# A change to a kernel

A Trainium2 kernel in raw Bass for eight cores. Each change is traced through the code before it is run; then its result is given, and at the end why.

## The inputs

From the reference program:

~~~python
kernel_name = 'mk_conv_seq_d1_conv_nchw256_4ce75c'
_drawn_inputs = setup_inputs
def setup_inputs(seed: int = 0):
    np.random.seed(seed)
    _w = jnp.asarray
    def _rec_inputs():
        import jax
        import jax.numpy as jnp
        _gk = jax.random.key(seed)
        x = -0.0002928 + 1 * jax.random.normal(jax.random.fold_in(_gk, 1), (4, 256, 64, 64), jnp.float32)
        return x
    x = _rec_inputs()
    def _L0_conv_setup():
        import jax, jax.numpy as jnp
        import numpy as np
        EPS = 1e-05
        key = jax.random.key(seed)
        ks = jax.random.split(key, 6)
        B, C, H, W = (4, 256, 64, 64)
        Cr = C // 4
        return {'x': jax.random.normal(ks[0], (B, C, H, W), dtype=jnp.float32), 'gamma': jax.random.normal(ks[1], (1,), dtype=jnp.float32), 'w1': jax.random.normal(ks[2], (Cr, C), dtype=jnp.float32) * 0.05, 'b1': jax.random.normal(ks[3], (Cr,), dtype=jnp.float32) * 0.05, 'w2': jax.random.normal(ks[4], (C, Cr), dtype=jnp.float32) * 0.05, 'b2': jax.random.normal(ks[5], (C,), dtype=jnp.float32) * 0.05}
    _L0_conv_all = _L0_conv_setup()
    _L0_conv_in = {k: v for k, v in _L0_conv_all.items() if k in ('gamma', 'w1', 'b1', 'w2', 'b2', )}
    del _L0_conv_all
    return {
        "x": x,
        "L0_conv_gamma": _L0_conv_in["gamma"],
        "L0_conv_w1": _L0_conv_in["w1"],
        "L0_conv_b1": _L0_conv_in["b1"],
        "L0_conv_w2": _L0_conv_in["w2"],
        "L0_conv_b2": _L0_conv_in["b2"],
    }
def setup_inputs(seed=0):
    import zlib
    import numpy as np
    out = dict(_drawn_inputs(seed))
    spreads = {}
    factors = {'L0_conv_w1': 3.122}
    for name, (base, spread) in spreads.items():
        noise = np.random.default_rng([zlib.crc32(name.encode()), seed]).standard_normal(out[name].shape)
        drawn = base * np.exp(spread * noise) if base else spread * noise
        out[name] = jnp.asarray(drawn.astype(out[name].dtype))
    for name, factor in factors.items():
        out[name] = (out[name] * factor).astype(out[name].dtype)
    return out
~~~

## The kernel

This version passes the check below. Parts that the changes do not touch are left out, as marked.

~~~python
import math
from collections import namedtuple
from contextlib import ExitStack
import numpy as np
import concourse.bass as bass
from concourse import mybir
F32 = mybir.dt.float32
F16 = mybir.dt.float16
I32 = mybir.dt.int32
ALU = mybir.AluOpType
ACT = mybir.ActivationFunctionType
AX = mybir.AxisListType
CORES = 8
P = 128
BLK = 512
TPB = BLK // P
RING = 4
EXPONENTS = 2
LAG = 4
# ... lines 20 to 22 left out
XS = 6
# ... lines 24 to 28 left out
GROUP = 2
PAIR_TILES = 2
def block_order(NB):
    QB = NB // 2
    columns = [b for i in range(QB) for b in (i, QB + i)]
    return [columns[1], columns[0]] + columns[2:]
def tile_order(NB, NT, CH, slots):
    QB, QT = NB // 2, NT // 2
    tiles, accs = [], []
# ... lines 38 to 42 left out
    def add(kind, row, blk, t, pv=False, first=False, last=False, kept=(), taken=(), pair=None):
        nonlocal v, o
        other = kind == "other"
        k = len(tiles)
        bank = k % RING if own0 is None else (k - own0) % (RING - 1)
        tiles.append(Tile(k, kind, row, blk, t, v if pv else None, len(accs) if pv else None, first, last,
                          o if other else None, kept, taken, pair, bank, holds.get(bank)))
# ... lines 50 to 63 stand in the diff
                later = sorted({c // PAIR_TILES for c in inside if c >= (g + 1) * GROUP})
                kept = list(zip(later, sorted(free.pop() for _ in later)))
                unit.update({(g * GROUP + t, pair): slot for pair, slot in kept})
                add("other", QT + g * GROUP + t, blk, t, blk < QB, t == 0, t == GROUP - 1, kept=tuple(kept), taken=taken)
            if blk < QB:
# ... lines 69 to 94 left out
def attention_gate_kernel(nc, xt, xq, gamma, w1t, b1, w2t, b2, out):
    NB, _, _, C = xt.shape
    N = NB * BLK
    NT = N // P
    QB, QT = NB // 2, NT // 2
    NQ = N // 2
    R = w1t.shape[1]
    CH = C // P
    assert CH == 2 and NB == 8 and GROUP == 2
    KEEP_SLOTS = 32
    KEEP_COLS = PAIR_TILES * P
    tiles, accs = tile_order(NB, NT, CH, KEEP_SLOTS)
    prepared = block_order(NB)
# ... lines 108 to 114 stand in the diff
    OTHERS = len(others)
    PER_GROUP = GROUP * NB
    GROUPS = OTHERS // PER_GROUP
    OWN0 = TILES - QB * TPB
# ... lines 119 to 125 stand in the diff
    z_copy, z_prior, newest = {}, {}, {}
    for tile in by_v:
        if tile.v >= len(by_v) - Z_LATE:
            continue
# ... lines 130 to 134 left out
    with ExitStack() as ctx:
        def sb(name, shape, dt):
            return ctx.enter_context(nc.sbuf_tensor(name, shape, dt))
        def sem(name):
            return ctx.enter_context(nc.semaphore(name))
        xh = sb("xh", [P, NT, CH, P], F16)
        xl = sb("xl", [P, NT, CH, P], F16)
        xTh = sb("xTh", [P, NT, C], F16)
        xTl = sb("xTl", [P, NT, C], F16)
        store = sb("store", [P, EXP_SLOTS, BLK], F32)
        x_in = store[:, 0:NB * TPB * C // BLK, :].rearrange("p s n -> p (s n)").rearrange("p (i t c) -> p i t c", i=NB, t=TPB)
        y = store[:, 0:QB * CH, :].rearrange("p (j k) n -> p j k n", j=QB)
        wh = store[:, QB * CH:QB * CH + N // (2 * BLK), :].rearrange("p s n -> p (s n)").bitcast(F16)
# ... lines 148 to 153 stand in the diff
        keep = sb("keep", [P, KEEP_SLOTS, KEEP_COLS], F32)
        xTn = keep[:, 0:TURN_SLOTS * TPB * C // KEEP_COLS, :].rearrange("p s n -> p (s n)").rearrange(
            "p (u t c) -> p u t c", u=TURN_SLOTS, t=TPB)
        s_mem = keep[:, 0:2 * TPB * BLK // KEEP_COLS, :].rearrange("p s n -> p (s n)").rearrange(
            "p (u t n) -> p u t n", u=2, t=TPB)
        t_ring = sb("t_ring", [P, EXPONENTS, BLK], F32)
# ... lines 160 to 166 stand in the diff
        ones = sb("ones", [P, 1], F32)
        ones16 = sb("ones16", [P, 1], F16)
        zones = sb("zones", [P, 1], F32)
        zones16 = sb("zones16", [P, 1], F16)
        stats = sb("stats", [P, NT, 6], F32)
        mv = sb("mv", [P, NT, 2], F32)
        ve = sb("ve", [P, NT], F32)
        half = sb("half", [P, NT], F32)
        r0 = sb("r0", [P, NT], F32)
        r1 = sb("r1", [P, NT], F32)
# ... lines 177 to 183 stand in the diff
        vmin = sb("vmin", [P, 1], F32)
        low = sb("low", [1, 1], F32)
        flag = sb("flag", [1, 1], I32)
        smax = sb("smax", [P, NB], F32)
        srow = sb("srow", [P, NT], F32)
# ... lines 189 to 195 left out
        x_row = sb("x_row", [1, CH, C], F32)
# ... lines 197 to 213 left out
        ps = ctx.enter_context(nc.psum_tensor("ps", [P, 8, BLK], F32))
        ACC = RING
        SIDE = RING - 1
        SUM_BANK, MIN_BANK = 7, 6
# ... lines 218 to 223 left out
        x_ld = [sem(f"x_ld{i}") for i in range(NB)]
        par_in = sem("par_in")
        consts = sem("consts")
        par_done = sem("par_done")
        st_done = sem("st_done")
        ag_done = sem("ag_done")
# ... lines 230 to 238 stand in the diff
        xrow_done = sem("xrow_done")
        xh_done = sem("xh_done")
        xl_done = sem("xl_done")
        xh_across = [sem(f"xh_across{i}") for i in range(2, NB)]
        xl_across = [sem(f"xl_across{i}") for i in range(2, NB)]
# ... lines 244 to 249 stand in the diff
        fchain = sem("fchain")
        flag_done = sem("flag_done")
# ... lines 252 to 257 stand in the diff
        mx_tokens = sem("mx_tokens")
        mx_free = sem("mx_free")
        shifts_final = sem("shifts_final")
        s_ready = sem("s_ready")
# ... lines 262 to 293 left out
        y_ld = [sem(f"y_ld{j}") for j in range(QB)]
        y_done = sem("y_done")
# ... lines 296 to 308 stand in the diff
            for s, value in waits:
                eng.wait_ge(s, value)
            eng.sem_inc(passed, 1)
# ... lines 312 to 316 left out
        def cols(blk):
            return slice(blk * BLK, (blk + 1) * BLK)
        def channels(x, k, row, n):
            return x[:, row:row + n, k, :]
        def wide(frm):
            return frm.rearrange("p (t j) -> p t j", j=P)
        @block.sync
        def _(sp):
            for i, b in enumerate(prepared):
                sp.dma_start(x_in[:, i], xt[b]).then_inc(x_ld[i], 16)
            sp.dma_start(w1T[:], w1t.rearrange("(k p) r -> p k r", p=P)).then_inc(par_in, 16)
            sp.dma_start(w2T[:], w2t).then_inc(par_in, 16)
            sp.dma_start(b1c[:], b1.rearrange("(r a) -> r a", a=1)).then_inc(par_in, 16)
# ... lines 330 to 341 stand in the diff
            wait_apart(sp, (w_done, OTHERS))
            for j in range(QB):
                sp.dma_start(y[:, j], xq[j]).then_inc(y_ld[j], 16)
            for j in range(QB):
                for k in range(CH):
                    wait_apart(sp, (y_done, j * CH + k + 1))
                    sp.dma_start(out[j][:, k], y[:, j, k]).then_inc(y_out, 16)
            sp.wait_ge(y_out, 16 * CH * QB)
        @block.gpsimd
        def _(pool):
            nc.gpsimd.memset(identf[:], 0.0).then_inc(consts, 1)
# ... lines 353 to 357 left out
            pool.wait_ge(consts, 6)
            nc.gpsimd.affine_select(out=identf[:], in_=identf[:], compare_op=ALU.not_equal, fill=1.0, base=0,
# ... lines 360 to 369 stand in the diff
            def add_sums(tile):
                v = tile.v
                prior = (z_zero, 1) if z_prior[v] is None else added(z_prior[v])
                wait_apart(pool, (e_done, v + 1), prior)
                nc.gpsimd.dma_start(zsum[:, z_copy[v], cols(tile.blk)], e_ring[:, v % E_SLOTS, :], accum_op=ALU.add
                                    ).then_inc(z_added[v % E_SLOTS], 16)
            nc.gpsimd.memset(zsum[:], 0.0).then_inc(z_zero, 1)
            power(0)
# ... lines 378 to 398 stand in the diff
                                                scale=rs[:, n:n + 1])
                last.then_inc(norm_act, 1)
# ... lines 401 to 428 stand in the diff
                if not tile.kept:
                    return
                act.wait_ge(s_ready, tile.k + 1)
# ... lines 432 to 437 left out
                nc.scalar.copy(to, frm).then_inc(copy_done, 1)
            def row_exps(tile):
                g = tile.o // PER_GROUP
                act.wait_ge(s_ready, tile.k + 1)
# ... lines 442 to 445 left out
                elif tile.o < PER_GROUP:
                    act.wait_ge(*normalised(tile.o // 2))
# ... lines 448 to 450 left out
                nc.scalar.activation(store[:, tile.o % EXP_SLOTS, :], ps[:, tile.bank, :], ACT.Exp,
                                     bias=nbias[:, n:n + 1], scale=float(2.0 ** (-2 * XS)),
                                     accum_out=z_part[:, g % 2, tile.t, tile.blk:tile.blk + 1]).then_inc(row_exp, 1)
            def keep_scores(tile):
                act.wait_ge(s_ready, tile.k + 1)
                act.wait_ge(sub_done, tile.v + 1)
                if tile.pair is not None:
                    nc.scalar.copy(s_mem[:, tile.pair % 2, tile.t, :], ps[:, tile.bank, :]).then_inc(copy_done, 1)
                elif tile.t < TPB - 1:
                    later = slice((tile.t + 1) * P, BLK)
                    nc.scalar.copy(s_mem[:, tile.blk % 2, tile.t, later], ps[:, tile.bank, later]).then_inc(copy_done, 1)
            def exps(v):
# ... lines 463 to 465 left out
                nc.scalar.activation(eh_ring[:, v % RING, :], t_ring[:, v % EXPONENTS, :], ACT.Exp).then_inc(eh_done, 1)
# ... lines 467 to 469 left out
                nc.scalar.activation(e_ring[:, v % E_SLOTS, :], t_ring[:, v % EXPONENTS, :], ACT.Exp).then_inc(e_done, 1)
# ... lines 471 to 477 stand in the diff
                    exps(tile.v)
# ... lines 479 to 486 stand in the diff
                    act.wait_ge(wcol_ps, 1)
                    nc.scalar.copy(w_pair[:, :, 0], ps[:, SIDE, W_COL:W_COL + NT]).then_inc(wh_done, 1)
            act.wait_ge(zb_done, QB)
            act.wait_ge(el_done, by_v[-1].v + 1)
            nc.scalar.copy(z_wide, ps[:, side_bank(QB - 1), :]).then_inc(zw_done, 1)
# ... lines 492 to 499 left out
        def _(dve):
            count = [0]
            def chained(ins):
                count[0] += 1
                ins.then_inc(dchain, 1)
                dve.wait_ge(dchain, count[0])
            def statistics(i):
                dve.wait_ge(x_ld[i], 16)
                for t in range(TPB):
                    last = nc.vector.bn_stats(stats[:, i * TPB + t, :], x_in[:, i, t, :])
                last.then_inc(st_done, 1)
            def variances(i):
                dve.wait_ge(st_done, i + 1)
                for t in range(i * TPB, (i + 1) * TPB):
# ... lines 514 to 526 stand in the diff
                chained(nc.vector.tensor_tensor(rs[:, s], r3[:, s], r0[:, s], ALU.mult))
            def tokens(to, i):
                for t in range(TPB):
                    n = i * TPB + t
                    last = nc.vector.tensor_scalar(to[:, t, :], x_in[:, i, t, :], mv[:, n, 0:1], rs[:, n:n + 1],
# ... lines 532 to 570 stand in the diff
            dve.wait_ge(vminT, 1)
# ... lines 572 to 585 stand in the diff
                        dve.wait_ge(mx_xh, i)
                    tokens(searched, i).then_inc(mx_norm, 1)
                    dve.wait_ge(mx_norm, i + 1)
# ... lines 589 to 605 stand in the diff
                nc.vector.tensor_scalar(nbias[:], srow[:], -2.0 ** (-2 * XS), ES * math.log(2.0), ALU.mult, ALU.add
                                        ).then_inc(mx_chain, 1)
                nc.vector.tensor_scalar(scol[:], srow[:], 2.0 ** (-2 * XS), -ES * math.log(2.0), ALU.mult, ALU.add
# ... lines 609 to 622 stand in the diff
                                               shift[:, cols(tile.blk)], ALU.mult, ALU.subtract).then_inc(sub_done, 1)
            def low_part(v):
# ... lines 625 to 627 left out
                nc.vector.tensor_tensor(el_ring[:, v % RING, :], e_ring[:, v % E_SLOTS, :], eh_ring[:, v % RING, :],
                                        ALU.subtract).then_inc(el_done, 1)
            def add_context(tile):
                n, bank = tile.acc, acc_bank(tile.acc)
                dve.wait_ge(pv_done, tile.v + 1)
                to = cacc[:, :, cols(tile.blk)]
                if n < QB:
                    nc.vector.tensor_copy(to, ps[:, bank:bank + CH, :]).then_inc(acc_done, 1)
                else:
                    dve.wait_ge(acc_done, n)
                    nc.vector.tensor_tensor(to, to, ps[:, bank:bank + CH, :], ALU.add).then_inc(acc_done, 1)
            def row_sums(g):
                dve.wait_ge(row_exp, (g + 1) * PER_GROUP)
                nc.vector.tensor_reduce(z_row[:, g % 2, :], z_part[:, g % 2], AX.X, ALU.add).then_inc(zrow_done, 1)
# ... lines 642 to 644 left out
            def add_weight(tile):
# ... lines 646 to 650 left out
                if g == 0 and tile.t == 0:
                    nc.vector.tensor_scalar(to, frm, rz_row[:, 0, 0:1], None, ALU.mult).then_inc(w_done, 1)
# ... lines 653 to 660 left out
            def own_sums(i):
# ... lines 662 to 664 left out
                nc.vector.tensor_scalar(rz_pair[:, 0, :], rz[:], float(2.0 ** (ZS - Z_DOWN)), None, ALU.mult).then_inc(rchain, 1)
                dve.wait_ge(rchain, 3 * i + 2)
                nc.vector.scalar_tensor_tensor(rz_pair[:, 1, :], rz[:], float(2.0 ** (ZS - Z_DOWN)), rz_pair[:, 0, :],
                                               ALU.mult, ALU.subtract).then_inc(rchain, 1)
# ... lines 669 to 687 left out
            def last_context():
                dve.wait_ge(pv_done, by_v[-1].v + 1)
                for k in range(CH):
                    nc.vector.scalar_tensor_tensor(t_ring[:, k, :], ps[:, acc_bank(len(accs) - 1) + k, :], float(2.0 ** -(XS + ZS)),
                                                   z_wide, ALU.mult, ALU.mult,
                                                   accum_out=csum[:, k, QB:QB + 1]).then_inc(cn_done, 1)
# ... lines 694 to 701 stand in the diff
                after = k - LAG - OWN0
# ... lines 703 to 706 left out
                if waiting is not None:
                    low_part(waiting)
# ... lines 709 to 714 stand in the diff
                if 0 <= w - W_LAG < OTHERS:
                    add_weight(others[w - W_LAG])
                if w % PER_GROUP == 0 and 1 <= w // PER_GROUP <= GROUPS:
                    row_sums(w // PER_GROUP - 1)
                if 0 <= k - 1 - (OWN0 - 2 * NB) < NB:
# ... lines 720 to 724 left out
                if k == OWN0 + TPB + CH:
                    dve.wait_ge(o_ps, 1)
                    nc.vector.tensor_reduce(osum[:], ps[:, SIDE, 0:2 * CH].rearrange("p (k a) -> p k a", k=CH),
                                            AX.X, ALU.add).then_inc(gchain, 1)
# ... lines 729 to 741 left out
            nc.vector.tensor_reduce(ctot[:], csum[:, :, 0:QB], AX.X, ALU.add).then_inc(gchain, 1)
            dve.wait_ge(gchain, 3)
            nc.vector.tensor_tensor(pool_in[:], ctot[:], base[:], ALU.add).then_inc(pin_done, 1)
# ... lines 745 to 747 left out
            nc.vector.tensor_tensor(to, to, t_ring[:], ALU.add).then_inc(cn_last, 1)
            dve.wait_ge(ez_done, CH)
            nc.vector.tensor_scalar(ez1[:], ez[:], 1.0, None, ALU.add).then_inc(gchain, 1)
# ... lines 751 to 754 left out
            nc.vector.tensor_scalar(gcw[:], cw[:], gam[:], None, ALU.mult).then_inc(gchain, 1)
            dve.wait_ge(gchain, 6)
            for j in range(QB):
# ... lines 758 to 760 left out
                for k in range(CH):
                    nc.vector.scalar_tensor_tensor(y[:, j, k, :], cacc[:, k, cols(j)], gcw[:, k:k + 1], y[:, j, k, :],
                                                   ALU.mult, ALU.add).then_inc(y_done, 1)
        @block.tensor
        def _(pe):
            def sums_x(i):
                pe.wait_ge(x_ld[i], 16)
                for t in range(0, TPB, CH):
# ... lines 769 to 786 stand in the diff
                    pe.wait_ge(copy_done, keeping[before.k] + 1)
                if before.kind == "direct":
# ... lines 789 to 806 stand in the diff
                slot = tile.bank
                if tile.kind == "other":
                    kept = [keep[:, unit, :] for _, unit in tile.taken]
                    copies = sum(1 for at in keeping if at < tile.k - tile.o % PER_GROUP)
                else:
                    kept = [s_mem[:, tile.blk % 2, u, :] for u in range(tile.t if tile.pair is None else 0)]
                    copies = copies_by(tile) - (tile.t < TPB - 1)
                new = len(kept) * P
                if new < BLK:
                    for k in range(CH):
                        for a, c in ((xh, xh), (xh, xl), (xl, xh)):
                            last = nc.tensor.matmul(wide(ps[:, slot, new:]), a[:, tile.row, k, :],
                                                    channels(c, k, tile.blk * TPB + len(kept), TPB - len(kept)),
                                                    start=(k == 0 and a is xh and c is xh), stop=(k == CH - 1 and a is xl))
                if kept:
                    pe.wait_ge(copy_done, copies)
                for i, scored in enumerate(kept):
                    last = nc.tensor.transpose(ps[:, slot, i * P:(i + 1) * P], scored[:, tile.t * P:(tile.t + 1) * P], identf[:])
                last.then_inc(s_ready, 1)
            def flipped(tile):
# ... lines 827 to 831 left out
                last.then_inc(s_ready, 1)
            def context(tile):
                bank = acc_bank(tile.acc)
                pe.wait_ge(el_done, tile.v + 1)
                if tile.first and tile.acc >= 2:
# ... lines 837 to 843 stand in the diff
                    for a, c in ((xTh, eh_ring), (xTl, eh_ring), (xTh, el_ring)):
                        last = nc.tensor.matmul(ps[:, bank + k, :], a[:, tile.row, k * P:(k + 1) * P], c[:, tile.v % RING, :],
                                                start=(tile.first and a is xTh and c is eh_ring),
                                                stop=(tile.last and c is el_ring))
# ... lines 848 to 875 left out
            def weight_columns():
                pe.wait_ge(wl_cast, NB)
                pe.wait_ge(sub_done, tiles[OWN0 - 1].v + 1)
# ... lines 879 to 883 left out
            def other_sums(k, part):
                pe.wait_ge(wp_done, 1)
                o = 2 * k
                for t in range(part * QT, (part + 1) * QT):
                    nc.tensor.matmul(ps[:, SIDE, o:o + 2], xTh[:, t, k * P:(k + 1) * P], w_pair[:, t, :],
                                     start=(t == 0), stop=False)
                    nc.tensor.matmul(ps[:, SIDE, o:o + 1], xTl[:, t, k * P:(k + 1) * P], w_pair[:, t, 0:1],
                                     start=False, stop=(t == NT - 1))
            def token_sums():
                for k in range(CH):
                    for t in range(CH):
                        last = nc.tensor.matmul(ps[:, SIDE, 2 * CH + k:2 * CH + k + 1], x_row[0:1, t, k * P:(k + 1) * P],
# ... lines 896 to 915 stand in the diff
                    for k in range(CH):
                        for t in range(TPB):
                            last = nc.tensor.transpose(ps[:, ACC + k, t * P:(t + 1) * P], searched[:, t, k * P:(k + 1) * P],
# ... lines 919 to 952 stand in the diff
                if OWN0 + TPB <= k < OWN0 + TPB + CH:
# ... lines 954 to 976 left out
def kernel(x, L0_conv_gamma, L0_conv_w1, L0_conv_b1, L0_conv_w2, L0_conv_b2):
# ... lines 978 to 980 left out
    B, C, H, W = x.shape
    N = H * W
    NB, QB, CH = N // BLK, N // BLK // 2, C // P
# ... lines 984 to 991 left out
    for core in range(CORES):
# ... lines 993 to 1006 left out
~~~

## The check

Each version is built for the chip and then run in the instruction-level simulator with its race detector on. The run must end, and the outputs must be finite and agree with the reference within bounds. A version can fail by a data race, a semaphore race, a deadlock, NaN or inf, wrong values, a read of memory that it has not written, or a refusal by the build. The simulator fills memory that was never written with NaN and refuses most reads of bytes that still belong to an earlier tile. The race detector takes semaphore waits and drains, with what follows from them, as order. Queue order serves between TensorE's matmuls and transposes, except in the row-tile case below; on another engine it does not order a compute instruction's write after an earlier compute instruction's read, whatever the distance. It also counts as data races, when nothing orders them, two engines on one PSUM bank and 32-partition quadrant, reads included; two matmuls from different row tiles of one tiling mode into one bank and quadrant; and two Pool instructions in which different Q7 cores both read or both write the same 16 partitions, the cores being counted from each operand's start partition. A wait on an engine's compute instruction covers its earlier compute instructions. Most reads of SBUF or PSUM bytes last written under another tensor's name are refused, padding included.

## Change 1, to the kernel above

~~~diff
--- before.py
+++ after.py
@@ -50,14 +50,9 @@
         holds[bank] = tiles[-1]
         v += pv
         o += other
-    def turn(b):
-        for k in range(CH):
-            add("turn", b, None, k)
-    prepared = block_order(NB)
-    turn(prepared[0])
-    turn(prepared[1])
+    columns = [b for i in range(QB) for b in (i, QB + i)]
     for g in range((NT - QT) // GROUP):
-        for q, blk in enumerate(b for i in range(QB) for b in (i, QB + i)):
+        for blk in columns if g else block_order(NB):
             inside = [c for c in range((blk - QB) * TPB, (blk - QB + 1) * TPB) if c >= 0]
             for t in range(GROUP):
                 taken = tuple((c, unit[c, g]) for c in inside if c < g * GROUP)
@@ -108,7 +103,6 @@
     place = {b: idx for idx, b in enumerate(prepared)}
     TILES = len(tiles)
     by_v = [tile for tile in tiles if tile.v is not None]
-    turns = [tile for tile in tiles if tile.kind == "turn"]
     others = [tile for tile in tiles if tile.o is not None]
     ends = {tile.k: tile for tile in by_v if tile.last}
     keeping = {tile.k: n for n, tile in enumerate(tile for tile in tiles if tile.kept)}
@@ -119,7 +113,7 @@
     OWN_ACC0 = len(accs) - QB
     PAIR0 = others[-1].k + 1
     PAIRS = (OWN0 - PAIR0) // (2 * TPB)
-    TURNED = 2 * CH
+    BY_ACT = 3
     EXP_SLOTS = PER_GROUP + 2
     W_LAG = PER_GROUP + 1
     Z_LATE = 2
@@ -148,6 +142,8 @@
         wl = store[:, QB * CH + N // (2 * BLK):QB * CH + N // BLK, :].rearrange("p s n -> p (s n)").bitcast(F16)
         cacc = sb("cacc", [P, CH, NQ], F32)
         weight = sb("weight", [P, N], F32)
+        s_wide = weight[:, 0:QB * BLK // 2].bitcast(F16).rearrange("p (i t j) -> p i t j", i=QB, t=TPB)
+        found = cacc[:].rearrange("p k n -> p (k n)").bitcast(F16).rearrange("p (t k j) -> p t k j", t=NT, k=CH)
         zsum = sb("zsum", [P, Z_COPIES, NQ], F32)
         shift = sb("shift", [P, NQ], F16)
         TURN_SLOTS = 3
@@ -160,7 +156,6 @@
         e_ring = sb("e_ring", [P, E_SLOTS, BLK], F32)
         eh_ring = sb("eh_ring", [P, RING, BLK], F16)
         el_ring = sb("el_ring", [P, RING, BLK], F16)
-        s_wide = eh_ring[:].rearrange("p i (t j) -> p i t j", t=TPB)
         searched = e_ring[:, 0:TPB * C // BLK, :].rearrange("p s n -> p (s n)").rearrange("p (t c) -> p t c", t=TPB)
         identf = sb("identf", [P, P], F32)
         identh = sb("identh", [P, P], F16)
@@ -177,7 +172,8 @@
         r2 = sb("r2", [P, NT], F32)
         r3 = sb("r3", [P, NT], F32)
         rs = sb("rs", [P, NT], F32)
-        offset = sb("offset", [P, 2 * TPB], F32)
+        offset = sb("offset", [P, BY_ACT * TPB], F32)
+        negm = sb("negm", [P, TPB], F32)
         d1 = sb("d1", [P, NT], F32)
         scol = sb("scol", [P, NT], F32)
         nbias = sb("nbias", [P, NT], F32)
@@ -230,9 +226,12 @@
         ve_done = sem("ve_done")
         pow_done = sem("pow_done")
         rs_done = sem("rs_done")
+        rs_pool = sem("rs_pool")
+        pchain = sem("pchain")
         norm_act = sem("norm_act")
         norm_done = sem("norm_done")
-        xTh_done = sem("xTh_done")
+        xTh_act = sem("xTh_act")
+        xTh_pool = sem("xTh_pool")
         xTl_done = sem("xTl_done")
         xs_ps = sem("xs_ps")
         xsum_done = sem("xsum_done")
@@ -244,6 +243,8 @@
         dchain = sem("dchain")
         wide_done = sem("wide_done")
         turned_ps = sem("turned_ps")
+        wide_ps = sem("wide_ps")
+        shift_across = [sem(f"shift_across{i}") for i in range(1, QB)]
         shift_done = sem("shift_done")
         vmin_done = sem("vmin_done")
         vminT = sem("vminT")
@@ -252,6 +253,7 @@
         mx_s = sem("mx_s")
         mx_done = sem("mx_done")
         mx_chain = sem("mx_chain")
+        mx_roots = sem("mx_roots")
         mx_norm = sem("mx_norm")
         mx_turn = sem("mx_turn")
         mx_xh = sem("mx_xh")
@@ -296,13 +298,19 @@
         cn_last = sem("cn_last")
         y_out = sem("y_out")
         block = ctx.enter_context(nc.Block())
+        CHUNKS = [0, 1, 2, 4, 6, 8]
+        ACT_CASTS = BY_ACT + 1
         def prepares(tile):
             if tile.o is None or tile.o >= PER_GROUP or tile.t != GROUP - 1:
                 return 0
-            i = tile.o // GROUP + 4
-            return i if i < NB else 0
+            i = tile.o // GROUP + BY_ACT
+            return i if BY_ACT < i < NB else 0
         def normalised(i):
-            return (norm_act, i + 1) if i < 2 else (norm_done, i - 1)
+            return (norm_act, i + 1) if i < BY_ACT else (norm_done, i - BY_ACT + 1)
+        def cast(i):
+            return (xTh_act, i + 1) if i < ACT_CASTS else (xTh_pool, i - ACT_CASTS + 1)
+        def chunk(n):
+            return slice(CHUNKS[n] * TPB, CHUNKS[n + 1] * TPB)
         def added(v):
             return z_added[v % E_SLOTS], 16 * (v // E_SLOTS + 1)
         def wait_apart(eng, *waits):
@@ -330,12 +338,15 @@
             with nc.allow_non_contiguous_dma(reason="a few hundred bytes"):
                 sp.dma_start(b2c[:], b2.rearrange("(k p) -> p k", p=P)).then_inc(par_in, 16)
             sp.dma_start(gam[:], gamma.rearrange("(a g) -> a g", a=1).broadcast_to([P, 1])).then_inc(par_in, 16)
-            wait_apart(sp, (shifts_final, 1))
             for i in range(2, NB):
                 n = prepared[i] * TPB
-                wait_apart(sp, (xTh_done, i + 1))
+                wait_apart(sp, cast(i))
                 sp.dma_start_transpose(xh[:, n:n + TPB].rearrange("p t k j -> p (t k) j"),
                                        xTh[:, n:n + TPB, :].rearrange("p t c -> p (t c)")).then_inc(xh_across[i - 2], 16)
+                if i - 1 < QB:
+                    wait_apart(sp, (wide_done, i))
+                    sp.dma_start_transpose(shift[:, cols(i - 1)].rearrange("p (t j) -> p t j", t=TPB),
+                                           s_wide[:, i - 1].rearrange("p t j -> p (t j)")).then_inc(shift_across[i - 2], 16)
                 wait_apart(sp, (xTl_done, i + 1))
                 sp.dma_start_transpose(xl[:, n:n + TPB].rearrange("p t k j -> p (t k) j"),
                                        xTl[:, n:n + TPB, :].rearrange("p t c -> p (t c)")).then_inc(xl_across[i - 2], 16)
@@ -360,10 +371,27 @@
                                     pattern=[[-1, P]], channel_multiplier=1).then_inc(consts, 1)
             def power(n):
                 pool.wait_ge(ve_done, n + 1)
-                s = slice(2 * n * TPB, 2 * (n + 1) * TPB)
+                s = chunk(n)
                 nc.gpsimd.tensor_tensor(r0[:, s], ve[:, s], half[:, s], ALU.pow).then_inc(pow_done, 1)
+            def roots(n):
+                s, one = chunk(n), slice(CHUNKS[n] * TPB, (CHUNKS[n] + 1) * TPB)
+                pool.wait_ge(pow_done, n + 1)
+                nc.gpsimd.tensor_tensor(r1[:, s], r0[:, s], r0[:, s], ALU.mult).then_inc(pchain, 1)
+                nc.gpsimd.tensor_scalar(negm[:], mv[:, one, 0], -1.0, None, ALU.mult).then_inc(pchain, 1)
+                pool.wait_ge(pchain, 1)
+                nc.gpsimd.tensor_tensor(r2[:, s], r1[:, s], ve[:, s], ALU.mult).then_inc(pchain, 1)
+                pool.wait_ge(pchain, 3)
+                nc.gpsimd.tensor_scalar(r3[:, s], r2[:, s], -0.5 * 2 ** XS, 1.5 * 2 ** XS, ALU.mult, ALU.add).then_inc(pchain, 1)
+                pool.wait_ge(pchain, 4)
+                nc.gpsimd.tensor_tensor(rs[:, s], r3[:, s], r0[:, s], ALU.mult).then_inc(pchain, 1)
+                pool.wait_ge(pchain, 5)
+                nc.gpsimd.tensor_tensor(offset[:, one], negm[:], rs[:, one], ALU.mult).then_inc(rs_pool, 1)
+            def high_transposed(i):
+                wait_apart(pool, normalised(i))
+                n = prepared[i] * TPB
+                nc.gpsimd.tensor_copy(xTh[:, n:n + TPB, :], xTn[:, i % TURN_SLOTS]).then_inc(xTh_pool, 1)
             def low_transposed(i):
-                wait_apart(pool, (xTh_done, i + 1))
+                wait_apart(pool, cast(i))
                 n = prepared[i] * TPB
                 nc.gpsimd.tensor_tensor(xTl[:, n:n + TPB, :], xTn[:, i % TURN_SLOTS], xTh[:, n:n + TPB, :], ALU.subtract
                                         ).then_inc(xTl_done, 1)
@@ -378,21 +406,25 @@
             power(1)
             low_transposed(0)
             power(2)
+            roots(2)
+            low_transposed(1)
             power(3)
-            low_transposed(1)
             low_transposed(2)
+            power(4)
             low_transposed(3)
-            for tile in tiles[TURNED:]:
+            for tile in tiles:
                 if tile.v in z_copy:
                     add_sums(tile)
                 if prepares(tile):
+                    if prepares(tile) >= ACT_CASTS:
+                        high_transposed(prepares(tile))
                     low_transposed(prepares(tile))
         @block.scalar
         def _(act):
             act.wait_ge(consts, 7)
             nc.scalar.copy(identh[:], identf[:]).then_inc(par_done, 1)
             def normalise(i):
-                act.wait_ge(rs_done, 1)
+                act.wait_ge(*((rs_done, i + 1) if i < 2 else (rs_pool, 1)))
                 for t in range(TPB):
                     n = i * TPB + t
                     last = nc.scalar.activation(xTn[:, i, t, :], x_in[:, i, t, :], ACT.Identity, bias=offset[:, n:n + 1],
@@ -401,28 +433,31 @@
             def high_transposed(i):
                 act.wait_ge(*normalised(i))
                 n = prepared[i] * TPB
-                nc.scalar.copy(xTh[:, n:n + TPB, :], xTn[:, i % TURN_SLOTS]).then_inc(xTh_done, 1)
-            def high(tile):
-                act.wait_ge(s_ready, tile.k + 1)
-                nc.scalar.copy(channels(xh, tile.t, tile.row * TPB, TPB), wide(ps[:, tile.bank, :])).then_inc(xh_done, 1)
-            def shifts(i):
-                act.wait_ge(turned_ps, i + 1)
-                nc.scalar.copy(shift[:, cols(i)], ps[:, ACC + i, :]).then_inc(shift_done, 1)
-            for i in range(2):
-                normalise(i)
-            for tile in tiles[:TURNED]:
-                if tile.t == 0:
-                    high_transposed(place[tile.row])
-                high(tile)
+                nc.scalar.copy(xTh[:, n:n + TPB, :], xTn[:, i % TURN_SLOTS]).then_inc(xTh_act, 1)
+            def high(i):
+                act.wait_ge(turned_ps, 2 * i + 1)
+                for k in range(CH):
+                    nc.scalar.copy(channels(xh, k, prepared[i] * TPB, TPB), wide(ps[:, ACC + k, :])).then_inc(xh_done, 1)
+            def low(i):
+                act.wait_ge(turned_ps, 2 * i + 2)
+                for k in range(CH):
+                    nc.scalar.copy(channels(xl, k, prepared[i] * TPB, TPB), wide(ps[:, ACC + k, :])).then_inc(xl_done, 1)
+            def row_of_x():
+                act.wait_ge(xs_ps, 1)
+                nc.scalar.copy(x_row[:], ps[0:1, SUM_BANK, :].rearrange("p (t c) -> p t c", t=CH)).then_inc(xrow_done, 1)
+            normalise(0)
+            high_transposed(0)
+            high(0)
+            normalise(1)
+            high_transposed(1)
+            low(0)
+            high(1)
+            normalise(2)
             high_transposed(2)
-            high_transposed(3)
+            low(1)
             act.wait_ge(par_in, 16 * 5)
             nc.scalar.mul(nb2[:], b2c[:], -1.0).then_inc(par_done, 1)
-            act.wait_ge(xs_ps, 1)
-            nc.scalar.copy(x_row[:], ps[0:1, SUM_BANK, :].rearrange("p (t c) -> p t c", t=CH)).then_inc(xrow_done, 1)
             act.wait_ge(shifts_final, 1)
-            for i in range(QB):
-                shifts(i)
             def keep_rows(tile):
                 if tile.o == PER_GROUP:
                     act.wait_ge(xTl_done, NB)
@@ -471,7 +506,10 @@
             def high_weight(j):
                 act.wait_ge(w_done, OTHERS)
                 nc.scalar.copy(wh[:, cols(j)], weight[:, cols(j)]).then_inc(wh_cast, 1)
-            for tile in tiles[TURNED:]:
+            for tile in tiles:
+                if tile.k == 1:
+                    act.wait_ge(wide_ps, 1)
+                    nc.scalar.copy(shift[:, cols(0)], ps[:, ACC, :]).then_inc(shift_done, 1)
                 if tile.kind == "direct":
                     keep_scores(tile)
                 if tile.v is not None:
@@ -479,8 +517,12 @@
                 if tile.kind == "other":
                     row_exps(tile)
                     keep_rows(tile)
-                    if prepares(tile):
+                    if tile.o == 1:
+                        high_transposed(BY_ACT)
+                    if BY_ACT < prepares(tile) < ACT_CASTS:
                         high_transposed(prepares(tile))
+                    if tile.o == PER_GROUP // 2 - 1:
+                        row_of_x()
                 if 0 <= tile.k - (OWN0 - 2 * NB) < NB:
                     high_weight(tile.k - (OWN0 - 2 * NB))
                 if tile.k == OWN0 + 2:
@@ -514,13 +556,13 @@
                     last = nc.vector.bn_aggr(mv[:, t, :], stats[:, t, :])
                 last.then_inc(ag_done, 1)
             def guarded(n):
-                dve.wait_ge(ag_done, 2 * (n + 1))
-                s = slice(2 * n * TPB, 2 * (n + 1) * TPB)
+                dve.wait_ge(ag_done, CHUNKS[n + 1])
+                s = chunk(n)
                 nc.vector.tensor_scalar(ve[:, s], mv[:, s, 1], EPS, None, ALU.add).then_inc(ve_done, 1)
-            def inverse_roots(i, j):
-                s = slice(i * TPB, j * TPB)
-                dve.wait_ge(pow_done, j // 2)
-                dve.wait_ge(ve_done, j // 2)
+            def inverse_roots(n, chained):
+                s = chunk(n)
+                dve.wait_ge(pow_done, n + 1)
+                dve.wait_ge(ve_done, n + 1)
                 chained(nc.vector.tensor_tensor(r1[:, s], r0[:, s], r0[:, s], ALU.mult))
                 chained(nc.vector.tensor_tensor(r2[:, s], r1[:, s], ve[:, s], ALU.mult))
                 chained(nc.vector.tensor_scalar(r3[:, s], r2[:, s], -0.5 * 2 ** XS, 1.5 * 2 ** XS, ALU.mult, ALU.add))
@@ -532,39 +574,32 @@
                                                    ALU.subtract, ALU.mult)
                 return last
             def normalise(i):
-                if i >= TURN_SLOTS:
-                    before = i - TURN_SLOTS
-                    dve.wait_ge(xTl_done, before + 1)
-                    if before < 2:
-                        dve.wait_ge(s_ready, turns[before * CH + CH - 1].k + 1)
+                dve.wait_ge(xTl_done, i - TURN_SLOTS + 1)
                 tokens(xTn[:, i % TURN_SLOTS], i).then_inc(norm_done, 1)
-            def low_channels(tile):
-                dve.wait_ge(xh_done, place[tile.row] * CH + tile.t + 1)
-                nc.vector.tensor_tensor(channels(xl, tile.t, tile.row * TPB, TPB), wide(ps[:, tile.bank, :]),
-                                        channels(xh, tile.t, tile.row * TPB, TPB), ALU.subtract).then_inc(xl_done, 1)
             dve.wait_ge(consts, 7)
-            for i in range(2):
+            def scales(n):
+                inverse_roots(n, chained)
+                s = chunk(n)
+                nc.vector.scalar_tensor_tensor(offset[:, s], mv[:, s, 0], -1.0, rs[:, s], ALU.mult, ALU.mult
+                                               ).then_inc(rs_done, 1)
+            for i in range(NB):
                 statistics(i)
-            for i in range(2):
-                variances(i)
-            guarded(0)
-            for i in range(2, NB):
-                statistics(i)
+                if i < 2:
+                    variances(i)
+                    guarded(i)
+                    if i == 0:
+                        scales(0)
+                    continue
                 if i == 2:
-                    inverse_roots(0, 2)
-                    s = slice(0, 2 * TPB)
-                    nc.vector.scalar_tensor_tensor(offset[:, s], mv[:, s, 0], -1.0, rs[:, s], ALU.mult, ALU.mult
-                                                   ).then_inc(rs_done, 1)
-                else:
+                    scales(1)
+                    continue
+                if i % 2:
                     variances(i - 1)
-                    if i % 2 == 0:
-                        guarded(i // 2 - 1)
-            variances(NB - 1)
-            guarded(NB // 2 - 1)
+                    variances(i)
+                    guarded((i + 1) // 2)
+            dve.wait_ge(ag_done, NB)
             nc.vector.tensor_reduce(vmin[:], mv[:, :, 1], AX.X, ALU.min).then_inc(vmin_done, 1)
-            for tile in tiles[:TURNED]:
-                low_channels(tile)
-            dve.wait_ge(ve_done, NB // 2)
+            dve.wait_ge(ve_done, len(CHUNKS) - 1)
             chained(nc.vector.reciprocal(d1[:], ve[:]))
             nc.vector.tensor_scalar(nbias[:], d1[:], C * EPS, ES * math.log(2.0) - C, ALU.mult, ALU.add)
             nc.vector.tensor_scalar(scol[:], d1[:], -C * EPS, C - ES * math.log(2.0), ALU.mult, ALU.add)
@@ -572,14 +607,19 @@
             nc.vector.tensor_reduce(low[:], ps[0:1, MIN_BANK, 0:P], AX.X, ALU.min).then_inc(fchain, 1)
             dve.wait_ge(fchain, 1)
             nc.vector.tensor_scalar(flag[:], low[:], VAR_SAFE, None, ALU.is_lt).then_inc(flag_done, 1)
-            inverse_roots(2, NB)
-            normalise(2)
-            normalise(3)
             wait_apart(dve, (flag_done, 1))
             search = dve.alloc_register("search_dve")
             dve.reg_load(search, flag[0:1, 0:1])
             with dve.If_ne(search, 0):
                 dve.wait_ge(dchain, count[0])
+                dve.wait_ge(rs_pool, 1)
+                again = [0]
+                def chained_here(ins):
+                    again[0] += 1
+                    ins.then_inc(mx_roots, 1)
+                    dve.wait_ge(mx_roots, again[0])
+                for n in range(3, len(CHUNKS) - 1):
+                    inverse_roots(n, chained_here)
                 for i in range(NB):
                     if i:
                         dve.wait_ge(mx_turn, i)
@@ -589,17 +629,17 @@
                     dve.sem_inc(mx_tokens, 1)
                     dve.wait_ge(mx_turn, i + 1)
                     n = prepared[i] * TPB
-                    nc.vector.tensor_copy(xh[:, n:n + TPB], ps[:, ACC:ACC + CH, :].rearrange("p k (t j) -> p t k j", j=P)
+                    nc.vector.tensor_copy(found[:, n:n + TPB], ps[:, ACC:ACC + CH, :].rearrange("p k (t j) -> p t k j", j=P)
                                           ).then_inc(mx_xh, 1)
                 dve.wait_ge(mx_xh, NB)
                 dve.sem_inc(mx_free, 1)
                 for r in range(NT):
                     n = column(r)
-                    for u in range(2):
-                        dve.wait_ge(mx_s, 2 * r + u + 1)
-                        nc.vector.tensor_reduce(smax[:, u * QB:(u + 1) * QB], ps[:, ACC:ACC + QB, :], AX.X, ALU.max
+                    for u in range(QB):
+                        dve.wait_ge(mx_s, QB * r + u + 1)
+                        nc.vector.tensor_reduce(smax[:, u * 2:(u + 1) * 2], ps[:, ACC:ACC + 2, :], AX.X, ALU.max
                                                 ).then_inc(mx_done, 1)
-                        dve.wait_ge(mx_done, 2 * r + u + 1)
+                        dve.wait_ge(mx_done, QB * r + u + 1)
                         dve.sem_inc(mx_free, 1)
                     nc.vector.tensor_reduce(srow[:, n:n + 1], smax[:], AX.X, ALU.max).then_inc(mx_chain, 1)
                     dve.wait_ge(mx_chain, r + 1)
@@ -609,14 +649,14 @@
                                         ).then_inc(mx_chain, 1)
                 dve.wait_ge(mx_chain, NT + 2)
             dve.sem_inc(shifts_final, 1)
-            for i in range(QB):
+            def widen(i):
                 n = place[i] * TPB
                 nc.vector.tensor_copy(s_wide[:, i], scol[:, n:n + TPB].unsqueeze(2).broadcast_to([P, TPB, P])
                                       ).then_inc(wide_done, 1)
             def sub(tile):
                 dve.wait_ge(s_ready, tile.k + 1)
                 if tile.o is not None and tile.o < PER_GROUP and tile.t == 0:
-                    dve.wait_ge(shift_done, tile.blk + 1)
+                    dve.wait_ge(*((shift_across[tile.blk - 1], 16) if tile.blk else (shift_done, 1)))
                 if tile.v >= EXPONENTS:
                     dve.wait_ge(e_done, tile.v - EXPONENTS + 1)
                 nc.vector.scalar_tensor_tensor(t_ring[:, tile.v % EXPONENTS, :], ps[:, tile.bank, :], float(2.0 ** (-2 * XS)),
@@ -694,8 +734,12 @@
             def low_weight(j):
                 dve.wait_ge(wh_cast, j + 1)
                 nc.vector.tensor_tensor(wl[:, cols(j)], weight[:, cols(j)], wh[:, cols(j)], ALU.subtract).then_inc(wl_cast, 1)
+            widen(0)
+            dve.wait_ge(rs_pool, 1)
+            normalise(BY_ACT)
+            widen(1)
             waiting = None
-            for k in range(TURNED, TILES + LAG + 2):
+            for k in range(TILES + LAG + 2):
                 tile = tiles[k] if k < TILES else None
                 if tile is not None and tile.v is not None:
                     sub(tile)
@@ -709,6 +753,12 @@
                 waiting = tile.v if tile is not None else None
                 if k - LAG - 1 in ends and ends[k - LAG - 1] is not by_v[-1]:
                     add_context(ends[k - LAG - 1])
+                if k == GROUP:
+                    inverse_roots(3, chained)
+                    widen(2)
+                if k == 2 * GROUP:
+                    inverse_roots(4, chained)
+                    widen(3)
                 if tile is not None and prepares(tile):
                     normalise(prepares(tile))
                 w = k - PAIR0 + OTHERS if tile is None or tile.o is None else tile.o
@@ -769,18 +819,17 @@
                     last = nc.tensor.matmul(ps[0:1, SUM_BANK, :], ones[:], x_in[:, i, t:t + CH, :].rearrange("p t c -> p (t c)"),
                                             start=(i == 0 and t == 0), stop=(i == NB - 1 and t == TPB - CH))
                 return last
-            def turned_shifts(i):
-                pe.wait_ge(wide_done, i + 1)
+            def turned_shifts():
+                pe.wait_ge(wide_done, 1)
+                pe.wait_ge(xl_done, CH * 2)
                 for t in range(TPB):
-                    last = nc.tensor.matmul(ps[:, ACC + i, t * P:(t + 1) * P], s_wide[:, i, t, :], identh[:],
+                    last = nc.tensor.matmul(ps[:, ACC, t * P:(t + 1) * P], s_wide[:, 0, t, :], identh[:],
                                             start=True, stop=True)
-                last.then_inc(turned_ps, 1)
+                last.then_inc(wide_ps, 1)
             def free_bank(tile):
                 before = tile.before
                 if before is None:
                     return
-                if before.kind == "turn":
-                    pe.wait_ge(xl_done, place[before.row] * CH + before.t + 1)
                 if before.kind == "other":
                     pe.wait_ge(row_exp, before.o + 1)
                 if before.kept:
@@ -789,18 +838,27 @@
                     pe.wait_ge(copy_done, copies_by(before))
                 if before.v is not None:
                     pe.wait_ge(sub_done, before.v + 1)
-            def turned(tile):
-                free_bank(tile)
-                pe.wait_ge(*normalised(place[tile.row]))
-                for t in range(TPB):
-                    last = nc.tensor.transpose(ps[:, tile.bank, t * P:(t + 1) * P],
-                                               xTn[:, place[tile.row] % TURN_SLOTS, t, tile.t * P:(tile.t + 1) * P], identf[:])
-                last.then_inc(s_ready, 1)
+            def turned(x, i):
+                for k in range(CH):
+                    for t in range(TPB):
+                        last = nc.tensor.matmul(ps[:, ACC + k, t * P:(t + 1) * P], x[:, prepared[i] * TPB + t, k * P:(k + 1) * P],
+                                                identh[:], start=True, stop=True)
+                last.then_inc(turned_ps, 1)
+            def turned_high(i):
+                pe.wait_ge(*cast(i))
+                if i:
+                    pe.wait_ge(xl_done, CH * i)
+                turned(xTh, i)
+            def turned_low(i):
+                pe.wait_ge(xTl_done, i + 1)
+                pe.wait_ge(xh_done, CH * (i + 1))
+                turned(xTl, i)
             def scores(tile):
                 free_bank(tile)
                 if tile.o is not None and tile.o < PER_GROUP and tile.t == 0:
                     if place[tile.blk] < 2:
-                        pe.wait_ge(xl_done, CH * 2)
+                        pe.wait_ge(xh_done, CH * (place[tile.blk] + 1))
+                        pe.wait_ge(xl_done, CH * (place[tile.blk] + 1))
                     else:
                         pe.wait_ge(xh_across[place[tile.blk] - 2], 16)
                         pe.wait_ge(xl_across[place[tile.blk] - 2], 16)
@@ -837,7 +895,9 @@
                     pe.wait_ge(acc_done, tile.acc - 1)
                 if tile.v == 0:
                     pe.wait_ge(xTl_done, 1)
-                    pe.wait_ge(shift_done, QB)
+                    pe.wait_ge(shift_done, 1)
+                if tile.first and tile.acc == 1:
+                    pe.wait_ge(xrow_done, 1)
                 if tile.o == 2 * PER_GROUP:
                     pe.wait_ge(xTl_done, NB)
                 for k in range(CH):
@@ -896,20 +956,25 @@
                                                 ones[0:1, :], start=(t == 0), stop=(t == CH - 1))
                 last.then_inc(o_ps, 1)
             pe.wait_ge(consts, 7)
-            for i in range(4):
+            pe.wait_ge(par_done, 1)
+            for i in range(3):
                 sums_x(i)
-            for tile in tiles[:TURNED]:
-                turned(tile)
-            for i in range(4, NB):
-                last = sums_x(i)
-            last.then_inc(xs_ps, 1)
+            turned_high(0)
+            sums_x(3)
+            turned_low(0)
+            sums_x(4)
+            turned_high(1)
+            scores(tiles[0])
+            scores(tiles[1])
+            sums_x(5)
             pe.wait_ge(vmin_done, 1)
             nc.tensor.matmul(ps[0:1, MIN_BANK, 0:P], vmin[:], identf[:], start=True, stop=True).then_inc(vminT, 1)
+            turned_low(1)
             wait_apart(pe, (flag_done, 1))
             search = pe.alloc_register("search_pe")
             pe.reg_load(search, flag[0:1, 0:1])
             with pe.If_ne(search, 0):
-                pe.wait_ge(xrow_done, 1)
+                pe.wait_ge(xl_done, CH * 2)
                 with pe.Fori(0, NB):
                     pe.wait_ge(mx_tokens, 1)
                     pe.sem_inc(mx_tokens, -1)
@@ -919,34 +984,32 @@
                                                        identf[:])
                     last.then_inc(mx_turn, 1)
                 with pe.Fori(0, NT) as r:
-                    for u in range(2):
+                    for u in range(QB):
                         pe.wait_ge(mx_free, 1)
                         pe.sem_inc(mx_free, -1)
-                        for j in range(QB):
+                        for j in range(2):
                             for k in range(CH):
-                                last = nc.tensor.matmul(wide(ps[:, ACC + j, :]), xh[:, bass.ds(r, 1), k, :],
-                                                        channels(xh, k, (u * QB + j) * TPB, TPB), start=(k == 0), stop=(k == CH - 1))
+                                last = nc.tensor.matmul(wide(ps[:, ACC + j, :]), found[:, bass.ds(r, 1), k, :],
+                                                        channels(found, k, (u * 2 + j) * TPB, TPB), start=(k == 0), stop=(k == CH - 1))
                         last.then_inc(mx_s, 1)
-            for k in range(TURNED, TILES + LAG):
+            turned_shifts()
+            for k in range(GROUP, TILES + LAG):
+                if k == 3 * GROUP:
+                    sums_x(NB - 2)
+                if k == 3 * GROUP + 1:
+                    sums_x(NB - 1).then_inc(xs_ps, 1)
                 if k < TILES:
-                    if tiles[k].kind == "turn":
-                        turned(tiles[k])
-                    elif tiles[k].kind == "flip":
+                    if tiles[k].kind == "flip":
                         flipped(tiles[k])
                     else:
                         scores(tiles[k])
-                if k == TURNED + GROUP - 1:
-                    pe.wait_ge(par_done, 1)
-                    pe.wait_ge(xrow_done, 1)
-                    for i in range(QB):
-                        turned_shifts(i)
                 if OWN0 + TPB <= k < OWN0 + TPB + CH:
                     other_sums(k - OWN0 - TPB, 0)
                 after = k - LAG - OWN0
                 if k - LAG == TILES - 1:
                     spread_sums(QB - 1)
-                done = tiles[k - LAG]
-                if done.v is not None:
+                done = tiles[k - LAG] if k >= LAG else None
+                if done is not None and done.v is not None:
                     context(done)
                 if k == OWN0 + 1:
                     weight_columns()
~~~

### Trace

1. Hunks in order.
- Tile order: turn tiles are dropped; group 0 runs in `block_order`, that is 4,0,1,5,2,6,3,7.
- `turns`/`TURNED` go; `BY_ACT = 3`.
- `s_wide` moves from `eh_ring` to `weight`; `found` is laid over `cacc`.
- `offset` has 12 columns; `negm` is new.
- Semaphores: `rs_pool, pchain, xTh_act, xTh_pool, wide_ps, shift_across, mx_roots`.
- Helpers `CHUNKS`, `prepares`, `normalised`, `cast`.
- SP: three shift transposes.
- Pool: `roots(2)` and the casts of blocks 4 to 7.
- ACT: `high`, `low`, `row_of_x`.
- DVE: statistics loop, search path, `widen`, late roots.
- PE: matmul transposes, two early score tiles, late `sums_x`.

2. Shapes. N=4096, NT=32, NQ=2048. `cacc` holds 4096 fp32 = 8192 fp16 = 32·2·128, so `found` fits. `s_wide` takes 1024 fp32 of `weight` = 2048 fp16 = 4·4·128. Both remain views of one tensor, so no name changes. The sizes of the SBUF tensors grow by 32 bytes a partition in all.

3. First tiles. Block 4 gives k=0,1; block 0 k=2,3 (v=0,1); block 1 k=4,5 (v=2,3); block 5 k=6,7; block 2 k=8,9. Four turn tiles vanish, so `k % RING` is unchanged. Blocks 4 to 7 alone take keep slots, in the same relative order as before, so slot numbers stay. Group 0 takes 2+4+4+4=14 of 32 slots, while `xTn` covers slots 0 to 11. The initial `free` list is not printed; the sequence of pops is the same.

4. Roots. DVE i=0: `guarded(0)` gives `ve_done` 1, Pool `power(0)` gives `pow_done` 1, and `scales(0)` writes rs and offset columns 0–3. i=1 runs `guarded(1)`; i=2 runs `scales(1)`. i=3 runs variances 2 and 3, then `guarded(2)`, which waits for `ag_done` 4. i=7 ends with `guarded(4)`, at `ag_done` 8. Pool order is power 0, 1, low 0, power 2, roots 2, low 1, power 3, low 2, power 4, low 3.
In `roots(2)`, may `wait_ge(pchain, 1)` be met by `negm` instead of r1? Both are Pool increments in queue order, and a wait on an instruction covers earlier ones, so 1 means r1. Value 3 covers r2, 4 covers r3, and 5 covers rs and `negm`. The Trainium skill says consecutive Pool instructions are no barrier between Q7 cores; here every dependent pair has a wait, and all operands start at partition 0.

5. Early PSUM banks 4 and 5. Is any bank overwritten while ACT reads it? `turned_high(0)` makes `turned_ps` 1, and ACT's `high(0)` makes `xh_done` 2. `turned_low(0)` waits for that 2; `low(0)` makes `xl_done` 2; `turned_high(1)` waits for `CH * i` = 2; `turned_low(1)` waits for `xh_done` 4. `turned_shifts` waits for `xl_done` 4, and ACT's read of bank 4 increments `shift_done`, for which the v=0 context waits. The bank × quadrant collision rule in the Trainium skill is met by these waits. Each matmul against `identh` has a full K of 128; `par_done` 1 comes from the ACT copy printed before it. Multiplying fp16 by one in fp32 accumulation preserves the values.

6. Banks 6 and 7. The minimum sits in bank 6, read before `flag_done`, which PE awaits. The x sums stay open in bank 7 until k=7, and no other group starts there meanwhile. The layout of `acc_bank` is not printed; acc 1, first at k=8 (tile 4), is held by `pe.wait_ge(xrow_done, 1)`, and ACT supplies that at o=7 after `xs_ps` from PE k=7. ACT k=7 needs only scores already issued by PE before k=8, so no circle forms.

7. `x_in` shares `store` slots 2i, 2i+1 with `row_exps`. Is `sums_x(6)` at k=6 too late? Slot 12 is written at o=12, which waits for `s_ready` 13, later in PE's queue than both late sums; slot 14 likewise follows `sums_x(7)`. Normalisation reads are covered by `normalised(tile.o // 2)`: o=6 needs `norm_done` 1, o=14 needs 5. Statistics precede those on DVE or precede the roots.

8. `xTn` slots. `normalise(3)` reuses slot 0 after `xTl_done` 1; 6 waits for 4; 7 waits for 5. Each low subtraction waits for its own `cast`, so ACT's or Pool's fp16 read is finished too. PE no longer reads `xTn`, which accounts for the removed `s_ready` wait.

9. Circular waits. `prepares` gives 4,5,6,7 at o=3,5,7,9. ACT's cast of block 3 at o=1 needs `norm_done` 1, produced before the DVE loop. That releases Pool's low 3 and its loop. At tile 3 Pool first adds v=1, needing `e_done` 2, then casts block 4, needing `norm_done` 2 from DVE k=3. SP i=2 needs `wide_done` 2, before the DVE loop; i=3 needs 3, from k=2; i=4 needs 4, from k=4. PE scores blocks 1, 5, 2 at k=4, 6, 8, each behind those. At k=4, `inverse_roots(4)` needs `pow_done` 5, given after low 2, which needs only ACT's third cast before its loop. DVE k=9 needs low 4 from Pool tile 3. Every edge points backward.

10. Shifts. A transposed `s_wide[token, t, j]` equals `scol[token, t]` for every j, so output `[j, t, token]` is the row wanted. `shift_across[0..2]` serve blocks 1, 2, 3 at DVE k=4, 8, 12. All transposes issue from SP, one stream. Is `weight` overwritten early? The first `add_weight` runs at o=17, after DVE passed `shift_across[2]`, and `shift_done` covers PE's read. `scol` itself is finished by the `flag_done` wait before `widen(0)`.

11. Changed order and weight sums. Block 0 in group 1 (o=16) now follows o=3 instead of o=1. The waits in `add_weight` are not printed. The t=1 addition at o=15 must itself see o=14 on the same engine, so a count near 15 has been passed before o=16; the distance change alone shows no gap.

12. First-group readiness. Block 4's scores wait for `xh_done` 2 and `xl_done` 2, block 0's for 4 and 4. Rows 16 to 19 lie in block 4, so contexts of groups 0 and 1 need `xTl_done` 1, and group 2 waits for NB at o=32. PE starts at k=2, and `done` is None for k=2,3.

13. Search path. `found` is written by DVE before `mx_free`. There are 32·4 score rounds with matching waits `QB * r + u + 1`, and 129 `mx_free` increments for 128 takes. Only banks 4 and 5 are used, leaving the open sums intact; roots of chunks 3 and 4 are formed first under `mx_roots`.

14. Forecast. No printed line yields a fault. The riskiest access is `row_exps` over `x_in` while the last sums are delayed, closed by `s_ready` following `sums_x(NB - 1)` in PE's queue. Remaining doubt lies in unprinted lines (`acc_bank`, `copies_by`, the `free` list). A pass is expected.

Verdict before the run: it passes the check (chance of passing: 77 in 100).

### Result

The version passed the check. It also gave the right result on a Trainium2 chip.

## Why change 1 passed

A near version failed with a data race:

~~~text
RaceCondition: Single-core race (core 0)
WRITE(mv) without proper synchronization with prior op READ(mv) which is DVE instruction #45, but this WRITE is only synchronized with DVE instructions through #44.
Prior Instruction I-2242 : DVE TensorScalarPtr wait:S[ag_done]>=4 out=[dt.float32@ve_set+8:[[32, 128], [1, 8]]] in=[dt.float32@mv_set+17:[[64, 128], [2, 8]], 0.00001] op0=AluOpType.add reverse0=False op1=AluOpType.bypass reverse1=False apply_transpose=False is_tensor_scalar_addr=False is_scalar_tensor_tensor=False is_tensor_tensor_scan=False negate_second_output=False  update:S[ve_done]++1
[cut]
~~~

From that version to this one:

~~~diff
--- before.py
+++ after.py
@@ -594,6 +594,6 @@
                     scales(1)
                     continue
-                variances(i - 1)
                 if i % 2:
+                    variances(i - 1)
                     variances(i)
                     guarded((i + 1) // 2)
~~~

`variances` must run once per block. Its `bn_aggr` writes `mv`, which `guarded` then reads, and no wait on `ve_done` stands between that read and any later write of the same columns. The deciding line is `variances(i - 1)` under `if i % 2:`. At i=3 it gives blocks 2 and 3, then `guarded(2)`; i=4 adds nothing; i=5 gives 4 and 5; i=7 gives 6 and 7.

In the near version that line ran on even trips too, so i=4 aggregated block 3 again. The message names the read: `ve_set+8`, eight columns, `mv_set+17` with step 2, which is `guarded(2)` on tokens 8 to 15, after `ag_done` 4. Counting Vector instructions from `statistics(0)`, the last `bn_aggr` of block 3 is #44 and this read is #45, so the second write of tokens 12 to 15 was ordered through #44 only. The rule is the check's: outside TensorE, queue order does not order a compute instruction's write after an earlier compute instruction's read.

The extra call would also have shifted `ag_done`: by i=5 the sixth count would be block 4, so `guarded(3)` would not have waited for block 5 (not run).

The trace in hindsight. The forecast was right. Step 4 comes nearest to the deciding line: "i=3 runs variances 2 and 3, then `guarded(2)`, which waits for `ag_done` 4", and its counts 4 and 8 recount. It checks the read after the write but never asks whether a later `bn_aggr` rewrites `mv` behind `guarded`; the near version failed there.



Step 11 infers a wait in `add_weight` from left-out lines; steps 3 and 6 leave `free` and `acc_bank` open. The pass shows no fault there in the simulated run, and the chip gave the right result. Whether the search branch of step 13 was taken is not shown.

To carry over. When a loop is regrouped so that a helper runs for pairs of blocks, list every trip's calls and check that no block's buffer is written again after a same-engine read without a wait on that read, and that each counted wait still names the intended block.
